# A change to a kernel

A Trainium2 kernel in raw Bass. Each change is traced through the code before it is run; then its result is given, and at the end why.

## The inputs

From the reference program:

~~~python
kernel_name = 'mk_adaln_d2_jaxref_r8_28c836'
~~~

The reference program's inputs, by name, type and shape:

~~~text
L0_attn_x: float32 [8, 256, 128]
L0_attn_w_qkv: float32 [384, 128]
L0_attn_w_gated: float32 [128, 128]
L0_attn_w_proj: float32 [128, 128]
L0_attn_gn_weight: float32 [128]
L0_attn_gn_bias: float32 [128]
L0_ffn_Wg: float32 [128, 8]
L0_ffn_W1: float32 [8, 128, 512]
L0_ffn_b1: float32 [8, 512]
L0_ffn_W2: float32 [8, 512, 128]
L0_ffn_b2: float32 [8, 128]
L0_c: float32 [8, 128]
L0_wmod: float32 [128, 768]
L1_attn_Wq: float32 [128, 128]
L1_attn_Wk: float32 [128, 128]
L1_attn_Wv: float32 [128, 128]
L1_attn_Wo: float32 [128, 128]
L1_ffn_router_w: float32 [8, 128]
L1_ffn_router_b: float32 [8]
L1_ffn_gate_w: float32 [8, 512, 128]
L1_ffn_up_w: float32 [8, 512, 128]
L1_ffn_down_w: float32 [8, 128, 512]
L1_c: float32 [8, 128]
L1_wmod: float32 [128, 768]
~~~

## The kernel

This version passes the check below. Parts that the changes do not touch are left out, as marked.

~~~python
from contextlib import ExitStack
from itertools import zip_longest
import numpy as np
import concourse.bass as bass
from concourse import mybir
F32 = mybir.dt.float32
BF16 = mybir.dt.bfloat16
I32 = mybir.dt.int32
U32 = mybir.dt.uint32
ALU = mybir.AluOpType
ACT = mybir.ActivationFunctionType
AX_X = mybir.AxisListType.X
P = 128
NB, T, C = 8, 256, 128
H, HD = 16, 8
E, F = 8, 512
TOK = NB * T
NT = TOK // P
KT = T // P
FK = F // P
CHOICES = 2
TILES = (CHOICES * TOK + E * (P - 1)) // P
RING = 4
EPS = 1e-5
FLOOR = 0.25
BIG = 3.0e38
PARTS = 3
HALF_ROWS = 64
# ... lines 29 to 35 stand in the diff
TWO_ONES = float(np.array([0x3F803F80], np.uint32).view(np.float32)[0])
CONST_COLS = [("ident", P), ("causal", P), ("same_head", P),
              ("head_avg", P), ("before", P), ("iota", P), ("expert_id", P), ("restart", P),
              ("quad", 4), ("stack_heads", 8), ("steps128", 16), ("trash", TILES), ("tile_id", 32), ("pid1", 1)]
CONST_AT, _o = {}, 0
for _n, _w in CONST_COLS:
    CONST_AT[_n] = (_o, _o + _w)
    _o += _w
CONST_N = _o
D_MAJOR = np.arange(C).reshape(H, HD).T.reshape(-1)
def shape_constants():
    out = np.zeros((P, CONST_N), np.float64)
    rotary = np.zeros((2, P, 2 * T), np.float64)
    def put(name, value):
        a, b = CONST_AT[name]
        out[:, a:b] = value
    p = np.arange(P)
    d, h = p % HD, p // HD
# ... lines 54 to 69 left out
    put("stack_heads", (p % HALF_ROWS - MAX_ROW)[:, None] // 2 == np.arange(HH)[None, :])
# ... lines 71 to 81 left out
LAYER0_TOTAL = {
    **dict.fromkeys(("x_t_ps", "h_t", "v_ps", "x_mid", "out_ps", "w_out", "o_t", "h_mul",
                     "h2_ps", "h2_t", "logits_ps", "logits", "qk_ps", "var", "rstd",
                     "mix3_", "mixed_x", "v_"), NB),
    **dict.fromkeys(("stats", "mv", "xh", "h_tok", "mix1_", "mixed"), 2 * NB),
# ... lines 87 to 92 left out
    "pv_": 4 * NB, "slot_ps": CHOICES * NT, "hot_lane": CHOICES * NT, "hot_vals": 2, "gb_bc": 16,
    **{f"mod_bc{r}": 16 * NB // 4 for r in range(4)},
    "h_stored": 16 * NB // 2, "pair_in": 32 * NB // 2,
# ... lines 96 to 103 left out
        for base in (name[:at], name[:at - 1]):
# ... lines 105 to 114 left out
def at_least(eng, sem, count, base=0):
    if count > 0:
        eng.wait_ge(sem, count + base)
def cnt(b):
    return max(0, min(b + 1, NB))
def adaln_layers(nc, ins, out):
    ctx = ExitStack()
    with ctx:
# ... lines 123 to 127 left out
        sem = Named(lambda name: handle["%s%s" % split_layer(name)[::2]])
        base = Named(lambda name: LAYER0_TOTAL[split_layer(name)[0]] * split_layer(name)[1]
                     if split_layer(name)[0] in LAYER0_TOTAL else 0)
        X = sb("X", [NT, C])
        consts = sb("consts", [CONST_N])
        c_t = sb("c_t", [2, NB])
        sc_t = sb("sc_t", [2, NB])
        mod_pad = sb("mod_pad", [P])
        mod_t = mod_pad[:, 0:2 * 6 * NB].rearrange("p (l k b) -> p l k b", l=2, k=6)
# ... lines 137 to 161 left out
        h_tok = sb("h_tok", [2, KT, C])
# ... lines 163 to 167 left out
        stack_q = sb("stack_q", [STACKS, H * T], BF16)
        stack_k = sb("stack_k", [STACKS, H * T], BF16)
# ... lines 170 to 180 left out
        o_t = sb("o_t", [2, T])
        mod_bc = sb("mod_bc", [4, 3 * C])
        gb_bc = sb("gb_bc", [NB, C])
        w_out = sb("w_out", [2, C])
        row_max = sb("row_max", [KT, H])
        max_parts = sb("max_parts", [2, KT, 2 * H], BF16)
        den_inv = sb("den_inv", [4, 8])
        logits = sb("logits", [E, NT])
# ... lines 189 to 219 left out
        gate_tmp = sb("gate_tmp", [3, 2 * 2, NB])
        neg_mask = sb("neg_mask", [P], BF16)
        def guests(host, host_dt, layout):
            axes = "abcd"[:len(host.shape) - 1]
            flat = host[(slice(None),) * len(host.shape)]
# ... lines 225 to 240 left out
        v_wide = [g for host in (stack_q, stack_k) for g in guests(host[:, STACKS - 2, :], BF16, [([KT, H * 32], F32)] * 2)]
        (mod_w,) = guests(stack_q[:, STACKS - 1, :], BF16, [([2, 6 * C], F32)])
        (sgate,) = guests(stack_q[:, STACKS - 1, :], BF16, [([6, T], F32)])
        (w_now,) = guests(stack_q[:, STACKS - 1, :], BF16, [([2, 2, F], F32)])
        hid_t, hid_g = guests(stack_k[:, STACKS - 1, :], BF16, [([2, F], F32)] * 2)
        rotary, w_qks, w_gate, state, k_tok = guests(
            stack_k[:, STACKS - 1, :], BF16, [([2, 2 * T], F32), ([2 * C], F32), ([C], F32), ([C], F32), ([C], F32)])
        y_mix, y_mix2, y_mix3, max_t = guests(qk, F32, [([KT, C], F32)] * 3 + [([2, T], BF16)])
        (v_y_t,) = guests(y_t, F32, [([KT, 8 * 48], F32)])
        y_keep, v_y_pad, y_tok = guests(y_pad, F32, [([2, 2 * T], F32), ([KT, 8 * 48], F32), ([KT, C], F32)])
        (q_half,) = guests(stack_q[:, 0:2, :], BF16, [([STACKS, HH * T], BF16)])
        (k_half,) = guests(stack_k[:, 0:2, :], BF16, [([STACKS, HH * T], BF16)])
# ... lines 253 to 263 left out
        bank = [ctx.enter_context(nc.psum_tensor(f"bank{i}", [P, 512], F32)) for i in range(4)]
        pair = [ctx.enter_context(nc.psum_tensor(f"pair{i}", [P, 1024], F32)) for i in range(2)]
        P0, P1, P2, Y0 = bank
        HIDDEN = P1[:, :], P2[:, :]
        UP = Y0[:, :], pair[0][:, 0:512]
        Y_ROWS = pair[0][:, 512:512 + C], pair[1][:, 0:C]
        parts_d = dram("parts_d", [2, 2, PARTS, 2, HD, H * T], BF16)
# ... lines 271 to 273 left out
        def const(name):
            a, b = CONST_AT[name]
            return consts[:, a:b]
        block = ctx.enter_context(nc.Block())
        def exp_cells(g):
            s0, t0 = ((0, 0), (0, P), (P, P))[g % 3]
            return [(4 * (g // 3) + n, s0, t0, P) for n in range(4)]
        def is_diagonal(g):
            return g % 3 != 1
        def diagonals(b, g):
            return 8 * b + sum(is_diagonal(i) for i in range(g + 1))
        def half_bank(g):
            return pair[1][:, (g % 2) * 512:(g % 2 + 1) * 512]
        LAG = {0: dict(scores=1, back=2, route=3, last=4, logits=4), 1: dict(max_rows=2, mods=3, back=4, logits=5, last=5)}
        def stages(l, s):
            got = {"front": s, "next": s + 1} | {k: s - v for k, v in LAG[l].items()}
            return {k: (b if 0 <= b < NB else None) for k, b in got.items()}
# ... lines 291 to 297 stand in the diff
        def _(sp):
            xv = ins["x"].rearrange("b (k p) c -> p (b k) c", p=P)
            sp.dma_start(X[:, 0:KT, :], xv[:, 0:KT, :]).then_inc(sem["x_in0"], 16)
            for l in range(2):
                sp.dma_start(mod_w[:, l, :], ins[f"wmod{l}"]).then_inc(sem["mod_in"], 16)
            sp.dma_start(consts[:, :], ins["consts"]).then_inc(sem["consts_in"], 16)
            sp.dma_start(w_qk[:, :], ins["w_qk0"]).then_inc(sem["attn_in"], 16)
            sp.dma_start(w_qks[:, :], ins["w_qks"]).then_inc(sem["attn_in"], 16)
            sp.dma_start(w_v[:, :], ins["w_v0"]).then_inc(sem["attn_in"], 16)
            sp.dma_start(w_gate[:, :], ins["w_gate"]).then_inc(sem["attn_in"], 16)
            sp.dma_start(rotary[:, :, :], ins["rotary"].rearrange("a p t -> p a t")).then_inc(sem["rotary_in"], 16)
            sp.dma_start(X[:, KT:NT, :], xv[:, KT:NT, :]).then_inc(sem["x_in1"], 16)
            sp.dma_start(w_proj[:, :], ins["w_proj0"]).then_inc(sem["late_in"], 16)
            sp.dma_start(gn[:, :], ins["gn"]).then_inc(sem["late_in"], 16)
            sp.dma_start(router_w[:, 0, :], ins["router_w0"]).then_inc(sem["late_in"], 16)
            sp.dma_start(router_w[:, 1, :], ins["router_w1"]).then_inc(sem["late_in"], 16)
            sp.dma_start(router_b[:, :], ins["router_b"].rearrange("(a e) -> a e", a=1).broadcast_to((P, E)))\
              .then_inc(sem["late_in"], 16)
            def store_h(l, b):
                sp.wait_ge(sem[f"h_tok{l}"], base[f"h_tok{l}"] + 2 * (b + 1))
                sp.dma_start(h_d[l][b * T:(b + 1) * T, :].rearrange("(k p) c -> p k c", p=P), h_tok[:, b % 2])\
                  .then_inc(sem[f"h_stored{l}_{b % 2}"], 16)
            def store_parts(l, b):
                sp.wait_ge(sem[f"part3_{l}"], base[f"part3_{l}"] + b + 1)
                d = parts_d[l, b % 2]
                at_least(sp, sem[f"stacked{l}_{b % 2}"], 192 * (b // 2), base[f"stacked{l}_{b % 2}"])
                sp.dma_start(d.rearrange("a s d (h t) -> (d h) (a s) t", t=T),
                             parts[:, b % 2, :, :].rearrange("p a (s t) -> p (a s) t", s=2))\
                  .then_inc(sem[f"parts_out{l}_{b % 2}"], 16)
            def load_stacks(l, b):
                d = parts_d[l, b % 2]
                sp.wait_ge(sem[f"parts_out{l}_{b % 2}"], base[f"parts_out{l}_{b % 2}"] + 16 * (b // 2 + 1))
                at_least(sp, sem["scores_exp"], SLOTS * cnt(b - STACKS))
# ... lines 331 to 337 stand in the diff
                          .then_inc(sem[f"stacked{l}_{b % 2}"], 16)
                        k_src = d[k_part, 1, :, heads]
                        if n > 1:
                            k_src = k_src.unsqueeze(1).broadcast_to((HD, n, HH * T))
# ... lines 342 to 355 stand in the diff
                        sp.wait_ge(sem[f"scattered{r}_{l}"],
                                   base[f"scattered{r}_{l}"] + LAYER0_TOTAL[f"scattered{r}"])
                at_least(sp, sem[f"mixed{l}"], 2 * cnt(b - 2), base[f"mixed{l}"])
                src = ye_d[l][0:CHOICES * TOK, :].rearrange("(a b k p) c -> b p a k c", a=CHOICES, k=KT, p=P)[b]
                for a in range(CHOICES):
                    sp.dma_start(y_pair[:, b % 2, a], src[:, a]).then_inc(sem[f"pair_in{l}_{b % 2}"], 16)
            def mod_of(l, kinds, b):
                rows = mod_d[0:2 * 6 * NB, :].rearrange("(l k b) c -> l k b c", l=2, k=6)
                return rows[l:l + 1, kinds, b, :]
            def load_mod(l, b):
                at_least(sp, sem[f"h_tok{l}"], 2 * cnt(b - 4), base[f"h_tok{l}"])
                if b == 0:
                    sp.wait_ge(sem["mod_stored"], 16)
                    if l == 1:
                        sp.wait_ge(sem["h_tok0"], 2 * NB)
                sp.dma_start(mod_bc[:, b % 4, :].rearrange("p (k c) -> p k c", k=3),
                             mod_of(l, slice(2, 5), b).broadcast_to((P, 3, C))).then_inc(sem[f"mod_bc{b % 4}_{l}"], 16)
            def load_gb(l):
                if l == 1:
                    sp.wait_ge(sem["mix3_0"], NB)
                sp.dma_start(gb_bc[:, :, :], mod_of(l, 5, slice(0, NB)).broadcast_to((P, NB, C))).then_inc(sem[f"gb_bc{l}"], 16)
            sp.wait_ge(sem["mod_rows"], 1)
            sp.dma_start(mod_d, mod_rows[:, :]).then_inc(sem["mod_stored"], 16)
            for s in STEPS[0]:
                b = stages(0, s)
                if b["scores"] is not None:
                    load_mod(0, b["scores"])
                    if b["scores"] == 0:
                        load_gb(0)
                if b["route"] is not None:
                    store_h(0, b["route"])
            sp.wait_ge(sem["v_ps0"], NB)
            sp.dma_start(w_qk[:, :], ins["w_qk1"]).then_inc(sem["w1_in"], 16)
            sp.dma_start(w_v[:, :], ins["w_v1"]).then_inc(sem["w1_in"], 16)
            sp.wait_ge(sem["w_out0"], NB)
            sp.dma_start(w_proj[:, :], ins["w_proj1"]).then_inc(sem["w1_in"], 16)
            for s in STEPS[1]:
                b = stages(1, s)
                if s == -1:
                    load_pair(0, 0)
                    load_pair(0, 1)
                elif s + 2 < NB:
# ... lines 398 to 411 stand in the diff
                sp.wait_ge(sem[f"scattered{r}_1"], base[f"scattered{r}_1"] + LAYER0_TOTAL[f"scattered{r}"])
            n = NT // LAST_LOADS
            src = ye_d[1][0:CHOICES * TOK, :].rearrange("(a h i p) c -> h p a i c", a=CHOICES, h=LAST_LOADS, p=P)
            for h in range(LAST_LOADS):
                for a in range(CHOICES):
                    sp.dma_start(last_pair[:, a, h * n:(h + 1) * n, :], src[h, :, a]).then_inc(sem[f"last_in{h}"], 16)
            for b in range(NB):
                sp.wait_ge(sem["mixed_x1"], base["mixed_x1"] + b + 1)
                sp.dma_start(ov[:, b], X[:, b * KT:(b + 1) * KT, :]).then_inc(sem["stored"], 16)
            sp.wait_ge(sem["stored"], 16 * NB)
        @block.tensor
        def _(pe):
            def transpose_x(l, b):
                pe.wait_ge(sem[f"xh{l}_0"], base[f"xh{l}_0"] + 2 * (b + 1))
                if b == 0 and l == 0:
                    pe.wait_ge(sem["consts_in"], 16)
                for k in range(KT):
# ... lines 429 to 438 left out
            def project_qks(b):
# ... lines 440 to 442 left out
                for side in range(2):
                    i = pe.matmul(P1[:, side * T:(side + 1) * T], w_qks[:, side * C:(side + 1) * C], h_t[:, b % 2],
# ... lines 445 to 453 left out
            def retention_scores(b, g):
# ... lines 455 to 458 left out
                for n in range(2):
                    rows = slice(32 * (2 * (g % 2) + n), 32 * (2 * (g % 2) + n + 1))
                    i = pe.matmul(pair[g % 2][:, n * 512:(n + 1) * 512].rearrange("p (j t) -> p j t", j=4),
                                  qk[rows, b % 3, T + ch * P:T + (ch + 1) * P], q_heads[b % 2][rows, :, ch * P:(ch + 1) * P],
# ... lines 463 to 478 left out
            def keys_to_tokens(b):
# ... lines 480 to 482 left out
                pe.transpose(P1[:, 0:P], qk[:, b % 3, T:T + P], const("ident")).then_inc(sem["k_tok_ps"], 1)
# ... lines 484 to 502 left out
            def project_out(l, b):
                pe.wait_ge(sem[f"o_t{l}"], base[f"o_t{l}"] + b + 1)
                pe.wait_ge(sem[f"w_out{l}"], base[f"w_out{l}"] + b + 1)
                for k in range(KT):
                    i = pe.matmul(P1[:, k * P:(k + 1) * P], o_t[:, b % 2, k * P:(k + 1) * P], w_out[:, b % 2, :],
                                  start=True, stop=True)
                i.then_inc(sem[f"out_ps{l}"], 1)
            def transpose_h2(l, b):
                pe.wait_ge(sem[f"h_tok{l}"], base[f"h_tok{l}"] + 2 * (b + 1))
                for k in range(KT):
                    i = pe.transpose(P0[:, k * P:(k + 1) * P], h_tok[:, b % 2, k], const("ident"))
                i.then_inc(sem[f"h2_ps{l}"], 1)
            def route_logits(l, b):
                pe.wait_ge(sem[f"h2_t{l}"], base[f"h2_t{l}"] + b + 1)
                if b == 0 and l == 0:
                    pe.wait_ge(sem["late_in"], 16 * 5)
                for k in range(KT):
                    i = pe.matmul((P2, P0)[l][:, k * E:(k + 1) * E], h2_t[:, k * P:(k + 1) * P], router_w[:, l, :],
                                  start=True, stop=True)
                i.then_inc(sem[f"logits_ps{l}"], 1)
            pe.wait_ge(sem["mod_in"], 32)
            pe.wait_ge(sem["silu_c"], 1)
            for l in range(2):
                for k in range(6):
                    i = pe.matmul(P2[:, (6 * l + k) * NB:(6 * l + k + 1) * NB], mod_w[:, l, k * C:(k + 1) * C],
                                  sc_t[:, l, :], start=True, stop=True)
            i.then_inc(sem["mod_t_ps"], 1)
            for s in STEPS[0]:
                b = stages(0, s)
                a, m, z, y = b["front"], b["scores"], b["back"], b["route"]
# ... lines 533 to 545 left out
                if s == 0:
                    pe.wait_ge(sem["mod_t"], 8)
                    pe.transpose(P1[:, 0:P], mod_pad[:, :], const("ident")).then_inc(sem["mod_rows_ps"], 1)
# ... lines 549 to 575 left out
                if y is not None:
# ... lines 577 to 582 left out
                    route_logits(0, y)
            def routing(l):
# ... lines 585 to 593 left out
                pe.matmul(P1[:, 0:E], ones_b[:, :], total_b[:, :], start=True, stop=True).then_inc(sem[f"counts_ps{l}"], 1)
# ... lines 595 to 642 left out
            def max_scores(b, g):
# ... lines 644 to 646 left out
                at_least(pe, sem["maxed"], SLOTS * b + g - 1)
                r = b % STACKS
                a, t0, keys, heads = max_cells(g)
                rows = slice(a * HALF_ROWS, a * HALF_ROWS + MAX_ROW)
                for n, h in enumerate(heads):
                    yield pe.matmul(ps[:, n * keys:(n + 1) * keys], q_half[rows, r, h * T + t0:h * T + t0 + P],
                                    k_half[rows, r, h * T:h * T + keys], start=(n == 0), stop=False,
                                    skip_group_check=True)
            def max_mask(b, g):
                _, _, keys, heads = max_cells(g)
                blocks = half[0][g % 2].rearrange("p (n s) -> p n s", n=len(heads))[:, :, keys - P:keys]
                pe.matmul(blocks, ident_b[:, :], neg_mask[:, :].unsqueeze(1).broadcast_to((P, len(heads), P)), start=False,
                          stop=True, skip_group_check=True).then_inc(sem["scores_max"], 1)
            def exp_scores(b, g):
                ps = half[1][g % 2]
                if g == 0:
                    pe.wait_ge(sem[f"max_in{b % 2}"], 32 * (b // 2 + 1))
                at_least(pe, sem["exped"], SLOTS * b + g - 1)
                r = b % STACKS
                for n, (h, s0, t0, cols) in enumerate(exp_cells(g)):
                    rows, at = slice(h // HH * HALF_ROWS, (h // HH + 1) * HALF_ROWS), h % HH * T
                    i = pe.matmul(ps[:, n * cols:(n + 1) * cols], k_half[rows, r, at + s0:at + s0 + P],
                                  q_half[rows, r, at + t0:at + t0 + cols], start=True, stop=True)
                    if n == 3:
                        i.then_inc(sem["scores_exp"], 1)
                    yield i
            def softmax_pv(b, g):
# ... lines 674 to 677 left out
                else:
                    pe.wait_ge(sem["exped"], SLOTS * b + g + 1)
# ... lines 680 to 682 left out
                for n, (h, s0, t0, cols) in enumerate(exp_cells(g)):
                    at = 48 * (4 * a + n) + 16 * j
                    out = 2 * t0 + a * P
                    i = pe.matmul(bank[32 * n:32 * n + 32, out:out + P], v_packed[b % 4][:, s0 // P, at:at + 32],
                                  probs[:, g % 4, n * P:(n + 1) * P], start=(g == 0), stop=(g == SLOTS - 1),
                                  skip_group_check=True)
                i.then_inc(sem["pv_1"], 1)
            def max_to_rows(b):
                pe.wait_ge(sem["max_parts"], 2 * (b + 1))
                for k in range(KT):
                    i = pe.transpose(P0[0:2 * H, k * 64:(k + 1) * 64].bitcast(BF16), max_parts[:, b % 2, k], ident_b[:, :])
                i.then_inc(sem["max_t_ps"], 1)
            def output_by_token(b):
                pe.wait_ge(sem["softmax_y"], b + 1)
                for k in range(4):
                    i = pe.transpose(P1[:, k * P:(k + 1) * P], y_keep[:, b % 2, k * P:(k + 1) * P], const("ident"))
                i.then_inc(sem["y_tok_ps"], 1)
            def output_by_channel(b):
                pe.wait_ge(sem["y_tok"], b + 1)
                for k in range(KT):
                    i = pe.transpose(P1[:, k * P:(k + 1) * P], y_tok[:, k, :], const("ident"))
                i.then_inc(sem["o_t_ps"], 1)
            for s in STEPS[1]:
                b = stages(1, s)
                a, mx, z, y = b["front"], b["max_rows"], b["back"], b["logits"]
                for g in range(SLOTS):
                    w, i = group_at(s, g, EXP_LEAD - 1)
                    m, j = group_at(s, g, MAX_LEAD - 1)
                    for _ in zip_longest(exp_scores(w, i) if w is not None else (), max_scores(m, j) if m is not None else ()):
                        pass
                    if m is not None:
                        max_mask(m, j)
                    w, i = group_at(s, g, EXP_LEAD + 1)
                    if w is not None:
# ... lines 717 to 749 stand in the diff
        def _(ve):
            def norm_stats(l, which, b):
                tag = f"{l}_{which}"
                for k in range(KT):
                    ve.bn_stats(stats[:, which, k], X[:, b * KT + k, :]).then_inc(sem[f"stats{tag}"], 1)
                ve.wait_ge(sem[f"stats{tag}"], base[f"stats{tag}"] + 2 * (b + 1))
                for k in range(KT):
                    ve.bn_aggr(mv[:, which, k], stats[:, which, k]).then_inc(sem[f"mv{tag}"], 1)
                ve.wait_ge(sem[f"mv{tag}"], base[f"mv{tag}"] + 2 * (b + 1))
                ve.tensor_scalar(var_eps[:, which, :], mv[:, which, :, 1], EPS, None, ALU.add).then_inc(sem[f"var{tag}"], 1)
            def norm_apply(l, which, b):
                tag = f"{l}_{which}"
                ve.wait_ge(sem[f"rstd{tag}"], base[f"rstd{tag}"] + b + 1)
                if which == 0:
                    at_least(ve, sem[f"x_t_ps{l}"], cnt(b - 2), base[f"x_t_ps{l}"])
                else:
                    at_least(ve, sem[f"h_mul{l}"], cnt(b - 2), base[f"h_mul{l}"])
# ... lines 767 to 769 left out
            def read_logits(l, b):
                ve.wait_ge(sem[f"logits_ps{l}"], base[f"logits_ps{l}"] + b + 1)
                dst = logits[:, :, b * KT:(b + 1) * KT].rearrange("p e k -> p k e")
                src = (P2, P0)[l][:, 0:KT * E].rearrange("p (k e) -> p k e", e=E)
                if l == 0:
                    ve.tensor_copy(dst, src).then_inc(sem[f"logits{l}"], 1)
                else:
                    ve.tensor_tensor(dst, src, router_b[:, :].unsqueeze(1).broadcast_to((P, KT, E)), ALU.add)\
                      .then_inc(sem[f"logits{l}"], 1)
            def add_to_x(l, b):
                ve.wait_ge(sem[f"out_ps{l}"], base[f"out_ps{l}"] + b + 1)
                xs = X[:, b * KT:(b + 1) * KT, :]
                ve.tensor_tensor(xs, P1[:, 0:T].rearrange("p (k c) -> p k c", k=KT), xs, ALU.add)\
                  .then_inc(sem[f"x_mid{l}"], 1)
            def mask_scores(b, g):
# ... lines 785 to 788 left out
                ve.tensor_tensor(probs[:, 2 * (g % 2):2 * (g % 2) + 2, :].rearrange("p a (n t) -> p (a n) t", t=P),
                                 pair[g % 2][:, :].rearrange("p (n t) -> p n t", t=P),
                                 const("causal").unsqueeze(1).broadcast_to((P, 8, P)), ALU.mult).then_inc(sem["masked"], 1)
# ... lines 792 to 818 left out
            def rotate(b):
# ... lines 820 to 825 left out
                ve.tensor_tensor(rot[:, 1], P1[:, :], rotary[:, 1], ALU.mult).then_inc(sem["rot_b"], 1)
# ... lines 827 to 841 left out
            raw = kinds(P2[:, 0:2 * 6 * NB].rearrange("p (l k b) -> p l k b", l=2, k=6))
# ... lines 843 to 855 left out
            for s in STEPS[0]:
                b = stages(0, s)
                a, m, z, y = b["front"], b["scores"], b["back"], b["route"]
                if b["logits"] is not None:
                    read_logits(0, b["logits"])
# ... lines 861 to 891 left out
            def routing(l):
# ... lines 893 to 898 left out
                over_e = lambda t: t.unsqueeze(1).broadcast_to((P, E, NT))
                L = logits[:, :, :]
                ve.wait_ge(sem[f"logits{l}"], base[f"logits{l}"] + NB)
# ... lines 902 to 923 left out
                done(ve.tensor_tensor(over[:, :, :], P1[:, 0:E].unsqueeze(2).broadcast_to((P, E, 16)),
                                      const("steps128").unsqueeze(1).broadcast_to((P, E, 16)), ALU.is_gt))
# ... lines 926 to 929 left out
                done(ve.scalar_tensor_tensor(out=place[:, :, :], in0=tile_start[:, :].unsqueeze(2).broadcast_to((P, E, NT)),
# ... lines 931 to 942 left out
                i = (ve.tensor_tensor(hot_tile[:, :, :], slot_tile[:, :].unsqueeze(2).broadcast_to((P, CHOICES * NT, TILES)),
                                      iota_b[:, 0:TILES].unsqueeze(1).broadcast_to((P, CHOICES * NT, TILES)),
# ... lines 945 to 949 left out
                for n in range(0, CHOICES * NT, LANES):
                    at_least(ve, sem[f"slot_ps{l}"], n - 3 * LANES, base[f"slot_ps{l}"])
                    ve.tensor_tensor(hot_lane[:, n % (4 * LANES):n % (4 * LANES) + LANES, :],
                                     iota_b[:, :].unsqueeze(1).broadcast_to((P, LANES, P)),
                                     slot_lane[:, n:n + LANES].unsqueeze(2).broadcast_to((P, LANES, P)), ALU.is_equal)\
                      .then_inc(sem[f"hot_lane{l}"], LANES)
                done(ve.tensor_tensor(ended[:, :, :], tile_end[:, :].unsqueeze(1).broadcast_to((P, TILES, E)),
                                      const("iota")[:, 0:TILES].unsqueeze(2).broadcast_to((P, TILES, E)), ALU.is_le))
# ... lines 958 to 1028 left out
            def max_of(b, g):
                ve.wait_ge(sem["scores_max"], SLOTS * b + g + 1)
# ... lines 1031 to 1034 left out
                if i < 2:
                    ve.tensor_reduce(row_max[:, 0, HH * a + 4 * i:HH * a + 4 * i + 4], ps.rearrange("p (h s) -> p h s", h=4),
                                     AX_X, ALU.max).then_inc(sem["maxed"], 1)
                else:
                    at = HH * a + 2 * (i - 2)
                    ve.tensor_reduce(row_max[:, 1, at:at + 2], ps.rearrange("p (h s) -> p h s", h=2), AX_X, ALU.max)\
                      .then_inc(sem["maxed"], 1)
            def split_max(b):
                ve.wait_ge(sem["maxed"], SLOTS * (b + 1))
# ... lines 1044 to 1049 left out
            def rest_of_qk(b):
                ve.wait_ge(sem["part1_1"], base["part1_1"] + b + 1)
                at_least(ve, sem["part3_1"], cnt(b - 2), base["part3_1"])
                ve.tensor_tensor(rest[:, b % 2, :], P0[:, :], parts[:, b % 2, 0, :], ALU.subtract).then_inc(sem["rest1_1"], 1)
            def divide(b):
                ve.wait_ge(sem["y_tok_ps"], b + 1)
                by_head = P1[:, :].rearrange("p (r x) -> p r x", x=16)
                ve.reciprocal(den_inv[:, :, :].rearrange("p k r -> p (k r)"), by_head[:, :, HD]).then_inc(sem["den_inv"], 1)
                ve.wait_ge(sem["den_inv"], b + 1)
                at_least(ve, sem["o_t_ps"], b)
                ve.tensor_tensor(y_tok[:, :, :].rearrange("p k c -> p (k c)").rearrange("p (r x) -> p r x", x=HD), by_head[:, :, 0:HD],
                                 den_inv[:, :, :].rearrange("p k r -> p (k r)").unsqueeze(2).broadcast_to((P, 32, HD)), ALU.mult)\
                  .then_inc(sem["y_tok"], 1)
            for s in STEPS[1]:
                b = stages(1, s)
                a, z, y, n = b["front"], b["back"], b["logits"], b["next"]
                if s == -1:
                    mix(0, 0)
                    mix_into_x(0, 0)
                    ve.wait_ge(sem["mixed_x0"], 1)
                    norm_stats(1, 0, 0)
                    mix(0, 1)
                    norm_apply(1, 0, 0)
                    mix_into_x(0, 1)
                for g in range(SLOTS):
                    m, i = group_at(s, g, MAX_LEAD)
                    if m is not None:
                        max_of(m, i)
                        if i == SLOTS - 1:
                            split_max(m)
                    if g == 0 and n is not None and n > 0:
                        ve.wait_ge(sem["mixed_x0"], n + 1)
# ... lines 1082 to 1103 stand in the diff
                if b < NB:
                    for k in range(KT):
                        i = b * KT + k
                        ve.wait_ge(sem["mix1_1"], base["mix1_1"] + i + 1)
                        ve.scalar_tensor_tensor(out=last_mix2[:, i, :], in0=last_pair[:, 1, i, :], scalar=weight[:, 1, i:i + 1],
                                                in1=last_mix1[:, i, :], op0=ALU.mult, op1=ALU.add).then_inc(sem["mixed1"], 1)
                if b >= 2:
                    xs = slice((b - 2) * KT, (b - 1) * KT)
                    ve.wait_ge(sem["mix3_1"], base["mix3_1"] + b - 1)
                    ve.tensor_tensor(X[:, xs, :], X[:, xs, :], last_mix3[:, xs, :], ALU.add).then_inc(sem["mixed_x1"], 1)
        @block.scalar
        def _(act):
            def modulate(l, b):
                act.wait_ge(sem[f"x_t_ps{l}"], base[f"x_t_ps{l}"] + b + 1)
                at_least(act, sem[f"v_ps{l}"], cnt(b - 2), base[f"v_ps{l}"])
                if b == 0 and l == 0:
                    act.wait_ge(sem["mod_t"], 8)
                act.activation(h_t[:, b % 2], P0[:, 0:T], ACT.Identity, bias=mod_t[:, l, 0, b:b + 1],
# ... lines 1122 to 1128 left out
            def first_part(l, b):
                at_least(act, sem[f"parts_out{l}_{b % 2}"], 16 * (b // 2), base[f"parts_out{l}_{b % 2}"])
                act.wait_ge(sem["qk_ps1"], base["qk_ps1"] + b + 1)
                act.copy(parts[:, b % 2, 0, :], P0[:, :]).then_inc(sem["part1_1"], 1)
            def second_part(l, b):
                act.wait_ge(sem[f"rest1_{l}"], base[f"rest1_{l}"] + b + 1)
                act.copy(parts[:, b % 2, 1, :], rest[:, b % 2, :]).then_inc(sem[f"part2_{l}"], 1)
            def keep_h2(l, b):
                act.wait_ge(sem[f"h2_ps{l}"], base[f"h2_ps{l}"] + b + 1)
                at_least(act, sem[f"logits_ps{l}"], b, base[f"logits_ps{l}"])
                act.copy(h2_t[:, :], P0[:, 0:T]).then_inc(sem[f"h2_t{l}"], 1)
# ... lines 1140 to 1151 left out
            for s in STEPS[0]:
                b = stages(0, s)
                a, m, z, y = b["front"], b["scores"], b["back"], b["route"]
                if a is not None:
                    modulate(0, a)
                if s == 0:
                    act.wait_ge(sem["mod_rows_ps"], 1)
                    act.copy(mod_rows[:, :], P1[:, 0:P]).then_inc(sem["mod_rows"], 1)
                if m is not None:
                    act.wait_ge(sem["k_tok_ps"], m + 1)
                    at_least(act, sem["state_ps"], m)
                    act.copy(k_tok[:, :], P1[:, 0:P]).then_inc(sem["k_tok"], 1)
                if z is not None:
                    act.wait_ge(sem["gn_avg_ps"], z + 1)
                    at_least(act, sem["gn_b"], z)
                    act.copy(gn_avg[:, :], P2[:, 0:2]).then_inc(sem["gn_avg"], 1)
                if a is not None:
# ... lines 1169 to 1172 left out
                    for k in range(KT):
                        to = v_wide[a % 4][:, k, :].rearrange("p (q x) -> p q x", q=4)
                        for j in range(4):
                            i = act.copy(to[:, :, 40 * j:40 * j + HD],
# ... lines 1177 to 1181 left out
                if m is not None:
                    act.wait_ge(sem["y_ps0_done"], m + 1)
                    at_least(act, sem["y_n"], cnt(m - 3))
                    act.copy(y_t[:, m % 3, :], Y0[:, 0:T]).then_inc(sem["y_kept"], 1)
                if y is not None:
                    keep_h2(0, y)
                if 0 <= s < STACKS:
                    act.copy(k_half[:, s, :].rearrange("p (h t) -> p h t", h=HH),
                             const("stack_heads").unsqueeze(2).broadcast_to((P, HH, T))).then_inc(sem["stack_heads"], 1)
                if a is not None:
                    load_expert(0, a)
            def expert_tiles(l):
                def keep_x_t(n, r):
                    act.wait_ge(sem[f"x_t_e_ps{l}"], base[f"x_t_e_ps{l}"] + n + 1)
                    act.copy(x_t[:, r % 2, :], P0[:, 0:P]).then_inc(sem[f"x_t{l}"], 1)
                def copy_first(n, r, e):
                    if l == 0:
                        act.copy(b_now[:, r, :], B1[:, bass.ds(e, 1), :].rearrange("p e k -> p (e k)")).then_inc(sem["w_now0"], 1)
                        act.copy(w_now[:, r % 2, 0, :], W1[:, bass.ds(e, 1), :].rearrange("p e f -> p (e f)"))\
                           .then_inc(sem["w_now0"], 1)
                    else:
                        act.copy(w_now[:, r % 2, 0, :], W1[:, bass.ds(e, 1), :].rearrange("p e f -> p (e f)"))\
                           .then_inc(sem["w_now1"], 1)
                        act.copy(w_now[:, r % 2, 1, :], W_up[:, bass.ds(e, 1), :].rearrange("p e f -> p (e f)"))\
# ... lines 1206 to 1245 left out
            act.wait_ge(sem["scores0"], 4 * NB)
            b2 = ins["b2"].rearrange("(a e) c -> a (e c)", a=1)
            act.dma_start(B2[:, :, :].rearrange("p e c -> p (e c)"), b2.broadcast_to((P, E * C))).then_inc(sem["experts0_in"], 16)
            gap_exp_of(0)
            expert_tiles(0)
            act.wait_ge(sem["y_ps0"], TILES)
            act.wait_ge(sem["w_now0"], 2 * TILES)
            act.wait_ge(sem["w2_now0"], 2 * TILES)
            for s in STEPS[1]:
                b = stages(1, s)
                a, z, mx, y = b["front"], b["back"], b["max_rows"], b["logits"]
                def keep_v():
                    act.wait_ge(sem["v_ps1"], base["v_ps1"] + a + 1)
                    if a == 0:
                        act.wait_ge(sem["v_ones"], 8)
                    at_least(act, sem["pv_1"], SLOTS * cnt(a - 4), base["pv_1"])
                    to = v_packed[a % 4].rearrange("p k (q x) -> p (k q) x", q=8)
                    got = P1[:, 0:T].rearrange("p (k a j n d) -> p (k a) n j d", k=KT, a=2, j=2, n=4)
# ... lines 1264 to 1269 stand in the diff
                if 0 <= s - 1 < E:
                    load_expert(1, s - 1)
                for g in range(SLOTS):
                    w, i = group_at(s, g, EXP_LEAD)
                    if w is not None:
                        act.wait_ge(sem["scores_exp"], SLOTS * w + i + 1)
                        at_least(act, sem["pv_1"], SLOTS * w + i - 3, base["pv_1"])
                        act.activation(probs[:, i % 4, :], half_bank(i), ACT.Exp, scale=float(HD) ** -0.5)\
# ... lines 1278 to 1305 stand in the diff
            for i in range(NT):
                if i % (NT // LAST_LOADS) == 0:
                    act.wait_ge(sem[f"last_in{i // (NT // LAST_LOADS)}"], 32)
                act.activation(last_mix1[:, i, :], last_pair[:, 0, i, :], ACT.Copy, scale=weight[:, 0, i:i + 1])\
                   .then_inc(sem["mix1_1"], 1)
        @block.gpsimd
        def _(gp):
            def inverse_root(l, which, b):
                gp.wait_ge(sem[f"var{l}_{which}"], base[f"var{l}_{which}"] + b + 1)
                gp.tensor_tensor(rstd[:, which, :], var_eps[:, which, :], half_neg[:, :], ALU.pow)\
                  .then_inc(sem[f"rstd{l}_{which}"], 1)
            def modulate_rows(l, b):
                gp.wait_ge(sem[f"xh{l}_1"], base[f"xh{l}_1"] + 2 * (b + 1))
                gp.wait_ge(sem[f"mod_bc{b % 4}_{l}"], base[f"mod_bc{b % 4}_{l}"] + 16 * (b // 4 + 1))
                wide = lambda k: mod_bc[:, b % 4, k * C:(k + 1) * C].unsqueeze(1).broadcast_to((P, KT, C))
                at_least(gp, sem[f"h_stored{l}_{b % 2}"], 16 * (b // 2), base[f"h_stored{l}_{b % 2}"])
                at_least(gp, sem[f"h2_ps{l}"], cnt(b - 2), base[f"h2_ps{l}"])
# ... lines 1323 to 1343 left out
            for dst, name in ((before_b, "before"), (iota_b, "iota"), (ident_b, "ident"), (tile_id_b, "tile_id")):
# ... lines 1345 to 1349 left out
            for s in STEPS[0]:
                b = stages(0, s)
                a, m, z, y, n = b["front"], b["scores"], b["back"], b["route"], b["next"]
# ... lines 1353 to 1361 left out
                if z is not None:
# ... lines 1363 to 1365 left out
                    gp.tensor_tensor(o_t[:, z % 2, :], y_n[:, :], sgate[:, z % 6, :], ALU.mult).then_inc(sem["o_t0"], 1)
# ... lines 1367 to 1372 left out
            def expert_tiles(l):
# ... lines 1374 to 1384 left out
                gp.tensor_tensor(hot_vals[:, :, 1, :], hot_tile[:, :, :],
                                 tile_id_b[:, :].unsqueeze(2).broadcast_to((P, CHOICES * NT, TILES)), ALU.mult)\
                  .then_inc(sem[f"hot_vals{l}"], 1)
                gp.wait_ge(sem[f"src_row{l}"], base[f"src_row{l}"] + 1)
                for r in range(2):
                    gp.wait_ge(sem[f"h_stored{l}_{r}"], base[f"h_stored{l}_{r}"] + 16 * (NB // 2))
# ... lines 1391 to 1397 left out
            def mix3(l, b):
# ... lines 1399 to 1402 left out
                gp.tensor_tensor(y_mix3[:, :, :], y_mix2[:, :, :], gb_bc[:, b, :].unsqueeze(1).broadcast_to((P, KT, C)),
# ... lines 1404 to 1409 left out
                gp.memset(v_packed[r].rearrange("p k (q x) -> p (k q) x", q=8)[:, :, 16:32], 0.0).then_inc(sem["v_ones"], 1)
            for s in STEPS[1]:
                b = stages(1, s)
                a, z, n = b["front"], b["back"], b["next"]
                if s == -1:
                    mix3(0, 0)
                    inverse_root(1, 0, 0)
                    mix3(0, 1)
                for g in range(SLOTS):
                    w, i = group_at(s, g, EXP_LEAD)
                    if w is not None and is_diagonal(i):
                        gp.wait_ge(sem["exped"], SLOTS * w + i + 1)
                        cells = probs[:, i % 4, :].rearrange("p (n t) -> p n t", t=P)
                        gp.affine_select(out=cells, in_=cells, compare_op=ALU.is_ge, fill=0.0, base=0,
                                         pattern=[[0, 4], [1, P]], channel_multiplier=-1)\
                          .then_inc(sem["probs_causal"], 1)
                    if g == 1 and n is not None and n > 0:
# ... lines 1427 to 1437 stand in the diff
            expert_tiles(1)
            gp.wait_ge(sem["gb_bc1"], base["gb_bc1"] + 16)
            for b in range(NB):
                rows = slice(b * KT, (b + 1) * KT)
                gp.wait_ge(sem["mixed1"], base["mixed1"] + 2 * (b + 1))
                gp.tensor_tensor(last_mix3[:, rows, :], last_mix2[:, rows, :],
                                 gb_bc[:, b, :].unsqueeze(1).broadcast_to((P, KT, C)), ALU.mult).then_inc(sem["mix3_1"], 1)
def kernel(**inputs):
    import concourse.bacc as bacc
    from concourse.bass_utils import run_bass_kernel_spmd
    a = {k: np.asarray(v) for k, v in inputs.items()}
    pair_swap = np.arange(C) ^ 1
    w_qkv = a["L0_attn_w_qkv"]
    q_w, k_w, v_w = w_qkv[0:C], w_qkv[C:2 * C], w_qkv[2 * C:]
    order = D_MAJOR
    consts, rotary = shape_constants()
    arrays = {
# ... lines 1455 to 1478 left out
    out = nc.dram_tensor("out_x", (NB, T, C), F32, kind="ExternalOutput").ap()
# ... lines 1480 to 1482 left out
~~~

## The check

Each version is built for the chip and then run in the instruction-level simulator with its race detector on. The run must end, and the outputs must be finite and agree with the reference within bounds. A version can fail by a data race, a semaphore race, a deadlock, NaN or inf, wrong values, a read of memory that it has not written, or a refusal by the build. The simulator fills memory that was never written with NaN and refuses most reads of bytes that still belong to an earlier tile.

## Change 1, to the kernel above

~~~diff
--- before.py
+++ after.py
@@ -29,7 +29,7 @@
 MAX_ROW = 48
 HH = H // 2
 SLOTS = 12
-MAX_LATE = 4
+MAX_LATE = 6
 LAST_LOADS = 4
 LANES = 4
 STACKS = 4
@@ -291,7 +291,7 @@
         def group_at(s, g, lead):
             k = SLOTS * s + g - lead
             return divmod(k, SLOTS) if 0 <= k < NB * SLOTS else (None, None)
-        EXP_LEAD = SLOTS * LAG[1]["mods"]
+        EXP_LEAD = SLOTS * LAG[1]["mods"] + 1
         MAX_LEAD = SLOTS + MAX_LATE
         STEPS = {l: range(-1, NB + LAG[l]["last"]) for l in range(2)}
         @block.sync
@@ -331,7 +331,7 @@
                 if b == 0:
                     sp.wait_ge(sem["stack_heads"], STACKS)
                 r = b % STACKS
-                for a in range(2):
+                for a in (1, 0):
                     row, heads = a * HALF_ROWS, slice(a * HH * T, (a + 1) * HH * T)
                     for k_part, n in ((0, 3), (1, 2), (2, 1)):
                         sp.dma_start(q_half[row:row + n * HD, r, :], d[0:n, 0, :, heads].rearrange("n d f -> d n f"))\
@@ -342,14 +342,6 @@
                         sp.dma_start(k_half[row:row + n * HD, r, :], k_src)\
                           .then_inc(sem[f"stacked{l}_{b % 2}"], 16)
                         row += n * HD
-            def stack_max(b):
-                sp.wait_ge(sem["max_t"], b + 1)
-                at_least(sp, sem["scores_exp"], SLOTS * cnt(b - STACKS))
-                for a in range(2):
-                    rows = slice(a * HALF_ROWS + MAX_ROW, (a + 1) * HALF_ROWS)
-                    sp.dma_start(q_half[rows, b % STACKS, :].rearrange("p (h t) -> p h t", h=HH),
-                                 max_t[a * H:(a + 1) * H, b % 2, :].unsqueeze(1).broadcast_to((H, HH, T)))\
-                      .then_inc(sem[f"max_in{b % 2}"], 16)
             def load_pair(l, b):
                 if b == 0:
                     for r in range(RING):
@@ -398,14 +390,11 @@
                     load_pair(0, s + 2)
                 if b["mods"] is not None:
                     load_mod(1, b["mods"])
+                if b["logits"] is not None:
+                    store_h(1, b["logits"])
                 if b["front"] is not None:
                     store_parts(1, b["front"])
-                if b["max_rows"] is not None:
-                    stack_max(b["max_rows"])
-                if b["front"] is not None:
                     load_stacks(1, b["front"])
-                if b["logits"] is not None:
-                    store_h(1, b["logits"])
             load_gb(1)
             ov = out.rearrange("b (k p) c -> p b k c", p=P)
             for r in range(RING):
@@ -717,33 +706,32 @@
                         softmax_pv(w, i)
                     if g == 0 and a is not None:
                         at_least(pe, sem["max_t"], cnt(s - 3))
+                        at_least(pe, sem["logits1"], cnt(s - 6), base["logits1"])
                         transpose_x(1, a)
-                    if g == 1 and y is not None:
-                        at_least(pe, sem["h_t1"], cnt(s), base["h_t1"])
-                        at_least(pe, sem["max_t"], cnt(s - 3))
-                        transpose_h2(1, y)
-                    if g == 2 and a is not None:
-                        at_least(pe, sem["h2_t1"], cnt(s - 5), base["h2_t1"])
+                    if g == 1 and a is not None:
                         project_qk(1, a)
-                    if g == 2 and z is not None:
+                    if g == 3 and z is not None:
                         at_least(pe, sem["v_1"], cnt(s - 1), base["v_1"])
                         output_by_token(z)
-                    if g == 5 and z is not None:
+                    if g == 6 and z is not None:
                         output_by_channel(z)
-                    if g == 5 and y is not None:
-                        at_least(pe, sem["part1_1"], cnt(s), base["part1_1"])
-                        at_least(pe, sem["rest1_1"], cnt(s), base["rest1_1"])
-                        route_logits(1, y)
                     if g == 7 and mx is not None:
                         at_least(pe, sem["part1_1"], cnt(s), base["part1_1"])
                         at_least(pe, sem["rest1_1"], cnt(s), base["rest1_1"])
-                        at_least(pe, sem["logits1"], cnt(s - 5), base["logits1"])
+                        at_least(pe, sem["logits1"], cnt(s - 6), base["logits1"])
                         max_to_rows(mx)
-                    if g == 7 and z is not None:
+                    if g == 8 and y is not None:
+                        at_least(pe, sem["part1_1"], cnt(s), base["part1_1"])
+                        at_least(pe, sem["rest1_1"], cnt(s), base["rest1_1"])
+                        at_least(pe, sem["max_t"], cnt(s - 2))
+                        transpose_h2(1, y)
+                    if g == 8 and z is not None:
                         project_out(1, z)
-                    if g == 9 and a is not None:
+                    if g == 10 and a is not None:
                         at_least(pe, sem["x_mid1"], cnt(s - 4), base["x_mid1"])
                         project_v(1, a, P1)
+                    if g == 10 and y is not None:
+                        route_logits(1, y)
             routing(1)
             expert_tiles(1)
         @block.vector
@@ -1082,22 +1070,22 @@
                         norm_stats(1, 0, n)
                     if g == 2 and a is not None:
                         rest_of_qk(a)
-                    if g == 3 and z is not None:
+                    if g == 4 and z is not None:
                         divide(z)
-                    if g == 5 and y is not None:
-                        read_logits(1, y)
-                    if g == 4 and n is not None and n > 0:
+                    if g == 5 and n is not None and n > 0:
                         norm_apply(1, 0, n)
-                    if g == 6 and 0 <= s and s + 2 < NB:
+                    if g == 7 and 0 <= s and s + 2 < NB:
                         mix(0, s + 2)
-                    if g == 8 and z is not None:
+                    if g == 9 and z is not None:
                         add_to_x(1, z)
                         ve.wait_ge(sem["x_mid1"], base["x_mid1"] + z + 1)
                         norm_stats(1, 1, z)
-                    if g == 9 and 0 <= s and s + 2 < NB:
+                    if g == 10 and 0 <= s and s + 2 < NB:
                         mix_into_x(0, s + 2)
-                    if g == 10 and z is not None:
+                    if g == 11 and z is not None:
                         norm_apply(1, 1, z)
+                    if g == 11 and y is not None:
+                        read_logits(1, y)
             routing(1)
             expert_tiles(1)
             for b in range(NB + 2):
@@ -1264,6 +1252,14 @@
                     for j in range(2):
                         i = act.copy(to[:, :, 32 * j:32 * j + HD].rearrange("p (m n) d -> p m n d", n=4), got[:, :, :, j])
                     i.then_inc(sem["v_1"], 1)
+                def stack_max(b):
+                    act.wait_ge(sem["max_t"], b + 1)
+                    at_least(act, sem["scores_exp"], SLOTS * cnt(b - STACKS))
+                    for a in range(2):
+                        rows = slice(a * HALF_ROWS + MAX_ROW, (a + 1) * HALF_ROWS)
+                        act.dma_start(q_half[rows, b % STACKS, :].rearrange("p (h t) -> p h t", h=HH),
+                                     max_t[a * H:(a + 1) * H, b % 2, :].unsqueeze(1).broadcast_to((H, HH, T)))\
+                          .then_inc(sem[f"max_in{b % 2}"], 16)
                 if s == -1:
                     mix1(0, 0)
                     mix1(0, 1)
@@ -1278,28 +1274,30 @@
                            .then_inc(sem["exped"], 1)
                     if g == 0 and a is not None:
                         modulate(1, a)
-                    if g == 1 and z is not None:
+                    if g == 2 and a is not None:
+                        first_part(1, a)
+                    if g == 2 and z is not None:
                         act.wait_ge(sem["pv_1"], base["pv_1"] + SLOTS * (z + 1))
                         at_least(act, sem["y_tok_ps"], cnt(z - 2))
                         act.copy(y_keep[:, z % 2, :], (Y0, P2)[z % 2][:, :]).then_inc(sem["softmax_y"], 1)
-                    if g == 2 and a is not None:
-                        first_part(1, a)
-                    if g == 4 and a is not None:
+                    if g == 3 and a is not None:
                         second_part(1, a)
                     if g == 5 and 0 <= s and s + 2 < NB:
                         mix1(0, s + 2)
-                    if g == 6 and z is not None:
-                        act.wait_ge(sem["o_t_ps"], z + 1)
-                        at_least(act, sem["out_ps1"], cnt(z - 2), base["out_ps1"])
-                        act.copy(o_t[:, z % 2, :], P1[:, 0:T]).then_inc(sem["o_t1"], 1)
                     if g == 7 and mx is not None:
                         act.wait_ge(sem["max_t_ps"], mx + 1)
                         at_least(act, sem[f"max_in{mx % 2}"], 32 * (mx // 2))
                         act.copy(max_t[0:2 * H, mx % 2, :], P0[0:2 * H, 0:P].bitcast(BF16)).then_inc(sem["max_t"], 1)
-                    if g == 9 and a is not None:
+                    if g == 7 and z is not None:
+                        act.wait_ge(sem["o_t_ps"], z + 1)
+                        at_least(act, sem["out_ps1"], cnt(z - 2), base["out_ps1"])
+                        act.copy(o_t[:, z % 2, :], P1[:, 0:T]).then_inc(sem["o_t1"], 1)
+                    if g == 8 and mx is not None:
+                        stack_max(mx)
+                    if g == 9 and y is not None:
+                        keep_h2(1, y)
+                    if g == 10 and a is not None:
                         keep_v()
-                    if g == 1 and y is not None:
-                        keep_h2(1, y)
             gap_exp_of(1)
             expert_tiles(1)
             act.wait_ge(sem["weights1"], base["weights1"] + 1)
@@ -1427,11 +1425,11 @@
                         inverse_root(1, 0, n)
                     if g == 2 and z is not None:
                         scale_w_out(1, z)
-                    if g == 5 and a is not None:
+                    if g == 4 and a is not None:
                         third_part(1, a)
                     if g == 7 and 0 <= s and s + 2 < NB:
                         mix3(0, s + 2)
-                    if g == 8 and z is not None:
+                    if g == 9 and z is not None:
                         inverse_root(1, 1, z)
                     if g == 11 and z is not None:
                         modulate_rows(1, z)
~~~

### Trace

1. The hunks in order.
- `MAX_LATE` 4→6, so `MAX_LEAD` = 18; `EXP_LEAD` = 37. They set trip indices of the max, exp and pv groups (`pair`, `Y0`, `P2`, `probs`).
- `load_stacks`: halves in order (1, 0), into `q_half`/`k_half`, semaphore `stacked`.
- `stack_max` leaves sync; `store_h(1, …)` now precedes `store_parts`.
- Tensor: P0 work is `transpose_x` g0, `project_qk` g1, `max_to_rows` g7, `transpose_h2` g8, `route_logits` g10. P1 work is at g3, g6, g8, g10. Waits on `logits1` and `max_t` change.
- Vector: `divide` g4, `norm_apply` n g5, `add_to_x` g9, `norm_apply` z g11, then `read_logits` g11.
- Scalar: `stack_max` issued here at g8; softmax copy g2, `second_part` g3, `o_t` g7, `keep_h2` g9, `keep_v` g10.
- Gpsimd: `third_part` g4, `inverse_root` z g9.

2. Group arithmetic. Scalar exp index is 12s+g-37, tensor `exp_scores` 12s+g-36, `softmax_pv` 12s+g-38, `max_scores` 12s+g-17, vector `max_of` 12s+g-18. Steps run -1..12. The last pv group, 95, falls at 12s+g = 133, s=11 g=1, so every group runs. Group 11 of max for batch b lands on vector at s=b+2, g=5, where `split_max` runs; `max_to_rows` is at s=b+2, g=7. `exp_scores(b, 0)` is at s=b+3, g=0, after `stack_max(b)` at s=b+2, g=8. The order is consistent.

3. Does `stack_max` on the scalar queue race on `max_in` or `max_t`? It waits `max_t >= b+1` before the DMAs. The next writer of the same `max_t` slot waits `max_in >= 32*(mx//2)`, so batch b-2's two DMAs have landed before batch b's are issued. Counts 32, 64, … cannot be met by other increments. Its `scores_exp` wait is 12*(b-3); batch b-4's last exp is at s=b-1, g=11, earlier than s=b+2. It closes.

4. Do the swapped halves matter? Twelve DMAs of 16 still give 192 in total, and destinations are disjoint. It closes.

5. Sync order: at step s, `store_h(1, s-5)` waits `h_tok1` from gpsimd step s-1, g=11. That work needs `mod_bc` for batch s-5, loaded at sync step s-2. `store_parts(s)` then needs only `third_part` at g4. No cycle is visible.

6. Deadlock among the engines. At step s: pv group 11 of z=s-4 runs at g1; scalar softmax copy g2; tensor transpose g3; vector `divide` g4; tensor g6; scalar `o_t` g7; tensor `project_out` g8; vector `add_to_x` g9; gpsimd g9; vector g11; gpsimd `modulate_rows` g11. The logits chain is tensor g8, scalar g9, tensor g10, vector g11. `exp_scores` needs the scalar exp of the preceding g. Each wait points to earlier (step, g) work or to the same slot in a consistent order. It closes on the printed lines.

7. P1: `output_by_token` at g3 overwrites what `add_to_x` read at step s-1, g9. For s≤8, `project_v` at step s-1, g10 has waited `x_mid1`. At s=9, max groups still run at g0..g4, and their `maxed` waits reach vector work of step 9. At s=10, is `add_to_x(1,5)` ordered before the g3 write? `transpose_h2(1,5)`, which used to supply that through `h_tok` at g1, is now at g8. The `softmax_y` wait requires pv group 11 of batch 6. Group 11 is diagonal, and its probabilities come from gpsimd's `affine_select` at step 10, g0, behind `inverse_root(1,1,5)`, which waits `var1_1`. That comes after `x_mid1`. The wait inside `softmax_pv` is partly left out (lines 674 to 677), but its `else: wait exped` implies the diagonal case waits for the mask. Step 11 is the same. No fault is established.

8. P0 during steps with a front batch (s≤7). `transpose_x` waits `max_t >= s-2` and `logits1 >= cnt(s-6)` = s-5, thus after `read_logits(1, s-6)` of step s-1. `project_qk` overwrites P0 at g1; its body is left out. `max_to_rows` waits `part1_1` and `rest1_1`. `transpose_h2` waits `max_t >= cnt(s-2)`, and `route_logits` waits `h2_t`, which comes after the scalar read. It closes.

9. P0 once there is no front batch. The hazard is `transpose_h2(1,y)` writing `P0[:, 0:256]` over the 16 columns that `read_logits(1, y-1)` reads. At s=8 and 9, `max_to_rows` waits `logits1 >= cnt(s-6)`, which covers it. At s=10 and 11 `mx` is None, but z is 6 and 7. `output_by_channel` at g6 waits `y_tok >= z+1`, incremented by vector `divide` at g4 of that step, behind `read_logits` of the previous step on the vector queue, which the Trainium skill's PSUM page calls strict FIFO. Covered.

10. At s=12, y=7; a, mx and z are all None, and no exp, max or pv group remains (indices 108+g, 127+g, 106+g, all above 95). Tensor therefore goes from `route_logits(1,6)` at step 11, g10 to `transpose_h2(1,7)` at step 12, g8. Its waits are `part1_1` 8, `rest1_1` 8, `max_t` cnt(10)=8, all met long before, and `h_tok1 >= base + 16`. There is no `logits1` wait.

11. Does `h_tok1` order `read_logits(1,6)` first? `h_tok` for batch 7 comes from `modulate_rows(1,7)` at gpsimd step 11, g11, which waits `xh1_1 >= base + 16`. Vector at step 11, g11 runs `norm_apply(1, 1, z)` for z=7 and only afterwards `read_logits(1, y)` for y=6. So the `xh` increment precedes the read, and the printed gpsimd waits (`xh`, `mod_bc`, `h_stored`, `h2_ps`) say nothing about the logits. `keep_h2` is no help: `logits_ps` shows that the matmul ended, not that vector read it, and it sits after the transpose anyway.

12. Hence the tensor write of P0 in step 12 and the vector read of P0 for batch 6 are unordered. In the kernel before the change, `read_logits` ran at g5 and `norm_apply` z at g10, so `xh` implied the read; moving both to g11 in this order loses that. The Trainium skill's PSUM page says a TensorE write and a VectorE read of one bank and quadrant must be kept apart by semaphores, as the chip does not arbitrate. In time, the gpsimd work may well let the read finish first, so values can be right; the missing order stands.

13. Remaining places: `keep_h2` reads P0 before `route_logits` overwrites it, by `h2_t`; `y_keep` alternates slots with a `y_tok_ps` wait. Neither shows a fault.

14. Weighing: one fault is established, in the drain step, on P0, independent of data. No earlier failure appears. The forecast is a data race between `transpose_h2(1,7)` and `read_logits(1,6)`.

Verdict before the run: it fails with a data race (chance of passing: 10 in 100).

### Result

The version failed with a data race.

~~~text
PsumBankConflict: PSUM bank conflict (core 0): PE WRITE(bank0) and the earlier DVE READ(bank0) both use PSUM bank 0, partitions 0-31, and nothing orders them: the earlier instruction is DVE instruction #796 and engine PE is only synchronized with DVE instructions through #795.
Prior Instruction I-6996 : DVE TensorTensor wait:S[logits_ps]>=15 out=[dt.float32@logits_set+12:[[128, 128], [1, 2], [16, 8]]] in=[dt.float32@bank0_set:[[512, 128], [1, 16]], dt.float32@router_b_set:[[8, 128], [0, 2], [1, 8]]] op=AluOpType.add  update:S[logits]++1
Current Instruction I-3649 :  PE Matmult wait:S[h_tok]>=32 out=[dt.float32@bank0_set:[[512, 128], [1, 128]]] in=[dt.float32@consts_set:[[1124, 128], [1, 128]], dt.float32@h_tok_set+256:[[512, 128], [1, 128]]] start_tensor_calc=True stop_tensor_calc=True is_transpose=True tile_size=(128, 128) tile_position=(0, 0) 
~~~

## Trying a fix

Steps 10 to 12 found it. DVE #796, `logits_ps` >= 15 (8+7), is `read_logits(1, 6)`; the PE write, `h_tok` >= 32 (16+16), is `transpose_h2(1, 7)`. PE needs `logits1` at base plus `y` before the transpose, which also orders `keep_h2`.

~~~diff
--- before.py
+++ after.py
@@ -725,4 +725,5 @@
                         at_least(pe, sem["rest1_1"], cnt(s), base["rest1_1"])
                         at_least(pe, sem["max_t"], cnt(s - 2))
+                        at_least(pe, sem["logits1"], y, base["logits1"])
                         transpose_h2(1, y)
                     if g == 8 and z is not None:
~~~

At step 12 the wait asks for base plus 7, which `read_logits(1, 6)` supplies at step 11, g 11, from `route_logits(1, 6)` at g 10. Every needed read belongs to the preceding step, so no cycle arises, and `y` = 0 adds no wait. The P1 order in the drain steps was recounted and holds. The remaining risk is a second fault in left-out lines that this one hid; a pass is likely. Chance of passing: 85 in 100.

The patched version passed the check.

The pass confirms that the `logits1` wait cures the fault; the patched version was not run on a chip. Up to step 11 the order already held, so only step 12 gains one. Calling `read_logits` before `norm_apply` at g 11 is another place to mend, untried. The forecast's "was recounted and holds" for P1 leans on left-out lines of `softmax_pv`, a guess.

## Why change 1 failed

The rule is that two engines on one bank and quadrant must be ordered by a semaphore; the Trainium skill's PSUM page gives it, and the chip does not arbitrate. Before the change the order was only implied: the vector queue ran `read_logits` at g 5 and `norm_apply` at g 10, so `xh1_1` covered the read. A chip is exposed to a collision or overwritten logits if the two meet; not run.

The trace in hindsight. Steps 10 and 11 decided it: the first found that step 12 lacks a `logits1` wait, the second that `xh1_1` is raised ahead of the read. Step 7 rested partly on the left-out opening of `softmax_pv`; the patched version keeps those lines and passes, which agrees with the step without proving its route. Step 6 was limited to printed lines, and the pass supports its finding of no deadlock. Step 5's "needs only" leaves out the printed `stacked` wait in `store_parts`; it counts DMAs that the same queue issued two batches earlier, so the finding of no cycle stands. Step 12's remark that values can be right was not tested.

To carry over. When a reschedule moves a PSUM read behind the operation whose semaphore had implied it, recheck each later writer of that bank, above all in the last drain step, where waits tied to other stages no longer run.
